# A change to a kernel

A Trainium2 kernel in raw Bass. Each change is traced through the code before it is run; then its result is given, and at the end why.

## The inputs

From the reference program:

~~~python
kernel_name = 'mk_adaln_d1_jaxref_r4_0a29e5'
_drawn_inputs = setup_inputs
def setup_inputs(seed: int=0):
    np.random.seed(seed)
    _w = jnp.asarray
    def _L0_attn_setup():
        import jax, jax.numpy as jnp
        import numpy as np
        B, C, L = (64, 128, 1024)
        key = jax.random.key(seed)
        x = jax.random.normal(key, (B, C, L), dtype=jnp.float32)
        return {'x': x}
    _L0_attn_in = _L0_attn_setup()
    def _L0_ffn_setup():
        import jax, jax.numpy as jnp
        import numpy as np
        D_MODEL = 1024
        D_FF = 2752
        key = jax.random.key(seed)
        k1, k2, k3, k4 = jax.random.split(key, 4)
        x = jax.random.normal(k1, (2, 512, D_MODEL), dtype=jnp.float32)
        W_gate = jax.random.normal(k2, (D_FF, D_MODEL), dtype=jnp.float32) * D_MODEL ** (-0.5)
        W_up = jax.random.normal(k3, (D_FF, D_MODEL), dtype=jnp.float32) * D_MODEL ** (-0.5)
        W_down = jax.random.normal(k4, (D_MODEL, D_FF), dtype=jnp.float32) * D_FF ** (-0.5)
        return {'x': x, 'W_gate': W_gate, 'W_up': W_up, 'W_down': W_down}
    _L0_ffn_in = _L0_ffn_setup()
    _L0_c = _w((lambda *s: np.random.randn(*s).astype(np.float32) * 0.05)(2, 1024))
    _L0_wmod = _w((lambda *s: np.random.randn(*s).astype(np.float32) * 0.05)(1024, 6 * 1024) * 1024 ** (-0.5))
    _d = {'L0_attn_x': _L0_attn_in['x'], 'L0_ffn_W_gate': _L0_ffn_in['W_gate'], 'L0_ffn_W_up': _L0_ffn_in['W_up'], 'L0_ffn_W_down': _L0_ffn_in['W_down'], 'L0_c': _L0_c, 'L0_wmod': _L0_wmod}
    _x0 = _d['L0_attn_x']
    _d['L0_attn_x'] = jax.random.normal(jax.random.fold_in(jax.random.key(seed), 1), (2, 2048, 1024), dtype=_x0.dtype)
    del _x0
    return _d
def setup_inputs(seed=0):
    import zlib
    import numpy as np
    out = dict(_drawn_inputs(seed))
    spreads = {}
    factors = {}
    for name, (base, spread) in spreads.items():
        noise = np.random.default_rng([zlib.crc32(name.encode()), seed]).standard_normal(out[name].shape)
        drawn = base * np.exp(spread * noise) if base else spread * noise
        out[name] = jnp.asarray(drawn.astype(out[name].dtype))
    for name, factor in factors.items():
        out[name] = (out[name] * factor).astype(out[name].dtype)
    return out
~~~

## The kernel

This version passes the check below. Parts that the changes do not touch are left out, as marked.

~~~python
import numpy as np
import concourse.bass as bass
from concourse import mybir
from concourse.alu_op_type import AluOpType as ALU
F32 = mybir.dt.float32
F32R = mybir.dt.float32r
ACT = mybir.ActivationFunctionType
P = 128
NB = 2
D = 1024
C = 2048
F = 2752
KD = D // P
CC = 256
T = NB * CC
NCH = C // CC
NPAIR = NCH // 2
NMOD = 6
FT = F // P
TAIL = F - FT * P
assert 2 * TAIL == P
HALF0 = (FT + 1) // 2
# ... lines 23 to 29 left out
NDN = 2 * KD
NSLOT = NGU + NDN
P_DN0 = HALF0
P_GU1 = P_DN0 + KD
# ... lines 34 to 53 stand in the diff
    h_lo = sb("h_lo", [HT, T], F32R, 54 * K)
# ... lines 55 to 65 stand in the diff
    def small(name, shape, dt=F32):
        size = int(np.prod(shape)) * 4
        t = sb(name, shape, dt, at[0])
# ... lines 69 to 84 stand in the diff
    cb1 = small("cb1", [NB, KD])
    gate_a = small("gate_a", [2, NB, KD])
    gate_t = small("gate_t", [2, NB, KD])
    score = small("score", [NB, NB, KD])
    prob = small("prob", [NB, NB, KD])
    tmp = [small(f"tmp{i}", [NB, KD]) for i in range(5)]
# ... lines 91 to 120 stand in the diff
    gu_bank_free, y_bank_free = sem("gu_bank_free"), sem("y_bank_free")
    silu_done, h_hi_done, h_ready = sem("silu_done"), sem("h_hi_done"), sem("h_ready")
# ... lines 123 to 129 stand in the diff
        return ap[:, None, :].broadcast_to([P, n, T])
    def tok(ap):
        return ap.rearrange("p k b c -> p k (b c)")
    def kind_of(p):
# ... lines 134 to 143 left out
    for first, end in ((0, 2), (2, P_DN0), (P_DN0, P_GU1), (P_GU1, P_TAIL), (P_TAIL, P_DN1), (P_DN1, P_DN1 + 1), (P_DN1 + 1, NSLOT)):
# ... lines 145 to 148 left out
    def steps(eng, one):
        for first, n, per in STEPS:
# ... lines 151 to 154 left out
            else:
                one(first, 0)
    block = nc.Block()
    with block as block:
# ... lines 159 to 194 stand in the diff
                if not (isinstance(e, int) and e == 0 and isinstance(ahead, int) and p < 2):
                    sp.wait_ge(lo_ready, e * NSLOT + ahead + (p - 1))
                if kind == "gu":
                    src = wgu[bass.ds(ahead + n, 1), :, :]
                elif kind == "tail":
                    src = wgut[0:1, :, :]
# ... lines 201 to 206 stand in the diff
                m = p - P_DN1
                sp.wait_ge(y_bank_free, e * NDN + ahead + (2 + KD + m + 1))
                sp.dma_start(out[bass.ds(e, 1), :, bass.ds((ahead + m) * T, T)].rearrange("o p t -> (o p) t"),
                             acc[:, bass.ds(ahead + m, 1), :, :].rearrange("p o b c -> p (o b c)")).then_inc(out_stored, 16)
            def chunk(e, last):
                def one(p, ahead):
# ... lines 213 to 216 left out
                    if p == 1 and not last:
                        sp.wait_ge(next_free, e + 1)
                        sp.dma_start(x2_next[:].rearrange("p k b c -> p (k b c)"),
                                     x[bass.ds(e + 1, 1), :, :].rearrange("o p w -> (o p) w")).then_inc(next_x, 16)
                        sp.dma_start(stat1.rearrange("p s t -> p (s t)"),
                                     stats_dram[bass.ds(e + 1, 1), :, :].rearrange("o s t -> o (s t)").broadcast_to(
# ... lines 223 to 229 stand in the diff
            sp.wait_ge(out_stored, 16 * KD * NCH)
        @block.gpsimd
# ... lines 232 to 249 stand in the diff
                                ins.then_inc(presum_ready, 1)
            chain0 = NPAIR * 2 * (per_half - 1)
            def chunk(e, first):
                count = [0]
                total = chunk_links
                def pause(sem_, value):
                    pool.wait_ge(sem_, value)
                    pool.sem_inc(pool_passed, 1)
                def link(ins):
                    ins.then_inc(pool_chain, 1)
                    count[0] += 1
                    pause(pool_chain, e * total + (chain0 + count[0]))
                if not first:
# ... lines 263 to 265 left out
                        if k < KD - 1:
                            ins.then_inc(acc_ready, 1)
                    link(ins)
                    pool.nop().then_inc(acc_ready, 1)
# ... lines 270 to 276 stand in the diff
                    link(g.tensor_tensor(hk[:, k, :], hk[:, k, :], stat1[:, 1, :], ALU.mult))
                    for n in range(NB):
                        cols = slice(n * CC, (n + 1) * CC)
                        g.tensor_scalar(pool_u[:, cols], h_next[:, k, n, :], coef[:, 0, n, k:k + 1],
# ... lines 281 to 292 left out
                    else:
                        g.tensor_tensor(pool_acc, pool_acc, xk[:, k, :], ALU.add).then_inc(sum2_ready, 1)
                pool.wait_ge(mean2_ready, e + 1)
                for k in range(KD):
# ... lines 297 to 299 left out
                    else:
                        link(g.tensor_tensor(pool_sq, hk[:, k, :], hk[:, k, :], ALU.mult))
                        ins = g.tensor_tensor(pool_acc, pool_acc, pool_sq, ALU.add)
                        if k < KD - 1:
                            link(ins)
                        else:
                            ins.then_inc(sq2_ready, 1)
# ... lines 307 to 322 left out
            pool.wait_ge(out_stored, (NCH - 1) * 16 * KD)
            for k in range(KD):
                g.tensor_copy(tok(acc)[:, k, :], tok(x2_next)[:, k, :]).then_inc(acc_ready, 1)
        @block.scalar
        def _(act):
            s = nc.scalar
# ... lines 329 to 374 stand in the diff
                act.wait_ge(raw_loaded[r], e * (8 * NSLOT) + 8 * ahead + (16 * (p // 2) + 16))
                if p >= 2:
                    act.wait_ge(slot_done, e * NSLOT + ahead + (p - 1))
                s.copy(w_hi[r][:, 0:size], w_raw[r][:, 0:size]).then_inc(hi_ready, 1)
            act.wait_ge(mod_done, NPART)
            split_hi(0, 0, 0)
            split_hi(1, 0, 0)
            def chunk(e, last):
                def one(p, ahead):
                    kind, n, _ = kind_of(p)
                    if kind != "dn":
                        rows = P if kind == "gu" else TAIL
                        act.wait_ge(slot_done, e * NSLOT + ahead + (p + 1))
                        act.wait_ge(gu_bank_free, e * NGU + ahead + (n + 1))
                        s.activation(sg[n % 2][0:rows, :], ps_gate[n % 2][0:rows, :], ACT.Silu).then_inc(silu_done, 1)
                    if not (last and p + 2 >= NSLOT):
                        split_hi(p + 2, ahead, e)
                    if p == P_GU1 - 1 and not last:
                        act.wait_ge(stat2_mm, e * 2 + 1)
                        s.mul(mean2, ps_mean2, 1.0 / D).then_inc(mean2_ready, 1)
                    if p == P_TAIL - 2 and not last:
                        act.wait_ge(stat2_mm, e * 2 + 2)
                        s.activation(std2, ps_var2, ACT.Sqrt, bias=eps_t[:, 0:1], scale=1.0 / D).then_inc(std2_ready, 1)
                    if p == P_DN1 and not last:
                        act.wait_ge(h_next_ready, e + 1)
                        for k in range(KD):
                            s.copy(xn_hi[:, k, :], tok(h_next)[:, k, :]).then_inc(xn_hi_ready, 1)
                steps(act, one)
            with act.Fori(0, NCH - 1) as e:
                chunk(e, False)
            chunk(NCH - 1, True)
        @block.vector
# ... lines 407 to 462 stand in the diff
            v.tensor_tensor(w1, sa, xs[:, 0:2], ALU.mult)
            v.tensor_tensor(w2, sa, sa, ALU.mult)
            v.tensor_tensor(w3[:, 0], ca1[:, 1], xs[:, 4], ALU.mult)
            link(v.tensor_tensor(w3[:, 1], ca1[:, 1], xs[:, 1], ALU.mult))
# ... lines 467 to 478 left out
            for m in range(NB):
                ins = v.tensor_tensor(score[:, :, m], score[:, :, m], w0, ALU.subtract)
# ... lines 481 to 485 left out
            for m in range(NB):
                ins = v.tensor_tensor(prob[:, :, m], prob[:, :, m], w1, ALU.mult)
            link(ins)
            ga = gate_a[:, 0]
            for n in range(NB):
                v.scalar_tensor_tensor(att[:, n, n], prob[:, n, n], 1.0, ga[:, n], ALU.add, ALU.mult)
                ins = v.tensor_tensor(att[:, n, 1 - n], prob[:, n, 1 - n], ga[:, n], ALU.mult)
            link(ins)
            for n in range(NB):
# ... lines 495 to 497 left out
                ins = v.tensor_tensor(w3[:, n], att[:, n, 1 - n], sa[:, 1 - n], ALU.mult)
            link(ins)
            v.tensor_tensor(coef[:, 2], w2, w3, ALU.add).then_inc(coef_ready, 1)
            dve.wait_ge(coef_ready, 1)
# ... lines 502 to 529 stand in the diff
            dve.sem_inc(acc_ready, KD)
            def split_lo(p, ahead, e):
                _, _, size = kind_of(p % NSLOT)
                r = p % 2
                dve.wait_ge(hi_ready, e * NSLOT + ahead + (p + 1))
                v.tensor_tensor(w_lo[r][:, 0:size], w_raw[r][:, 0:size], w_hi[r][:, 0:size].bitcast(F32),
                                ALU.subtract).then_inc(lo_ready, 1)
            split_lo(0, 0, 0)
            split_lo(1, 0, 0)
            def chunk(e, last):
                def one(p, ahead):
                    kind, n, _ = kind_of(p)
                    if kind == "gu":
# ... lines 543 to 551 left out
                        v.tensor_tensor(h_lo[:, tile, :].rearrange("p o t -> p (o t)"), prod[:],
                                        h_hi[:, tile, :].rearrange("p o t -> p (o t)").bitcast(F32),
                                        ALU.subtract).then_inc(h_ready, 1)
                    elif kind == "tail":
# ... lines 556 to 562 left out
                        v.tensor_tensor(h_hi[TAIL:P, HT - 1, :], prod[0:TAIL, :], h_hi[0:TAIL, HT - 1, :].bitcast(F32),
                                        ALU.subtract).then_inc(h_ready, 1)
                    else:
# ... lines 566 to 569 left out
                        for b in range(NB):
                            tile = acc[:, bass.ds(ahead + m, 1), b, :].rearrange("p o c -> p (o c)")
                            ins = v.scalar_tensor_tensor(tile, ps_y[n % 2][:, b * CC:(b + 1) * CC],
# ... lines 573 to 575 left out
                        split_lo(p + 2, ahead, e)
                    if p == P_TAIL - 2 and not last:
                        dve.wait_ge(std2_ready, e + 1)
                        v.reciprocal(rstd2, std2).then_inc(rstd2_ready, 1)
# ... lines 580 to 588 stand in the diff
            chunk(NCH - 1, True)
        @block.tensor
        def _(pe):
# ... lines 592 to 638 stand in the diff
                ins.then_inc(slot_done, 1)
            def down(p, ahead, e):
                _, n, _ = kind_of(p)
                half = n // KD
                r = p % 2
                bank = ps_y[n % 2]
# ... lines 645 to 660 left out
            def loop(slot, first, n, e):
                with pe.Fori(0, n // 2) as i:
                    for u in range(2):
                        slot(first + u, 2 * i, e)
# ... lines 665 to 671 stand in the diff
                    mm(ps_mean2, ones[:], pool_acc, start=True, stop=True).then_inc(stat2_mm, 1)
                loop(gate_up, P_GU1, HALF1 - 1, e)
                if not last:
                    pe.wait_ge(sq2_ready, e + 1)
                    mm(ps_var2, ones[:], pool_acc, start=True, stop=True).then_inc(stat2_mm, 1)
# ... lines 677 to 686 left out
def kernel(L0_attn_x, L0_ffn_W_gate, L0_ffn_W_up, L0_ffn_W_down, L0_c, L0_wmod):
    import concourse.bacc as bacc
    from concourse.bass_utils import run_bass_kernel_spmd
    xin, wg, wu, wd, c, wmod = (np.asarray(a) for a in (L0_attn_x, L0_ffn_W_gate, L0_ffn_W_up, L0_ffn_W_down, L0_c, L0_wmod))
# ... lines 691 to 695 left out
    halves = [np.stack(blocks[:HALF0]), np.stack(blocks[HALF0:])]
    dn = np.stack([h.reshape(HT, P, KD, P).transpose(2, 1, 0, 3) for h in halves])
    arrays = {
        "x": chunks_of(xin),
        "wgu": np.ascontiguousarray(gu).reshape(FT, P, GU),
# ... lines 701 to 706 stand in the diff
    args = [nc.dram_tensor(n, a.shape, mybir.dt.from_np(a.dtype), kind="ExternalInput").ap() for n, a in arrays.items()]
    out = nc.dram_tensor("out", (NCH, P, KD * T), F32, kind="ExternalOutput").ap()
    build(nc, *args, out)
# ... lines 710 to 712 left out
~~~

## The check

Each version is built for the chip and then run in the instruction-level simulator with its race detector on. The run must end, and the outputs must be finite and agree with the reference within bounds. A version can fail by a data race, a semaphore race, a deadlock, NaN or inf, wrong values, a read of memory that it has not written, or a refusal by the build. The simulator fills memory that was never written with NaN and refuses most reads of bytes that still belong to an earlier tile.

## Change 1, to the kernel above

~~~diff
--- before.py
+++ after.py
@@ -34,20 +34,26 @@
 P_TAIL = P_GU1 + HALF1
 P_DN1 = P_TAIL + 1
 assert NSLOT == P_DN1 + KD and NSLOT % 2 == 0 and NGU % 2 == 0
-WPART = 512
+WPART = 256
 NPART = NMOD * D // WPART
 LPP = WPART // P
-SQ_RING = 4
+WM_RING = 3
+WM_BODY = 6
+TSL = T // P
+SQ_PER = 2
+NSQ = KD // SQ_PER
+PRE = KD // 2
+assert NPAIR % 2 == 0 and WM_BODY % WM_RING == 0 and WM_BODY * NPAIR // 2 * 2 == NPART and NMOD % 2 == 0
 EPS = 1e-5
 GATE_MIN = 0.25
 SCORE_SCALE = float(np.float32(1.0) / np.sqrt(np.float32(C)))
-def build(nc, x, wgu, wgut, wdn, cT, wmod, out):
+def build(nc, x, wgu, wgut, wdn, cT, eye, wmod, out):
     base = (nc.sbuf_base + 63) // 64 * 64
     K = 1024
     def sb(name, shape, dt, at):
         return nc.alloc_sbuf_tensor_at(name, [P] + shape, dt, offset=base + at)
-    xbuf = [sb("xbuf0", [2, KD, NB, CC], F32, 76 * K), sb("xbuf1", [2, KD, NB, CC], F32, 0)]
-    dbuf = sb("dbuf", [2, KD, NB, CC], F32, 32 * K)
+    xbuf = [sb("xbuf0", [2, KD, NB, CC], F32, 32 * K), sb("xbuf1", [2, KD, NB, CC], F32, 64 * K)]
+    dbuf = [sb("dbuf0", [2, KD, NB, CC], F32, 96 * K), sb("dbuf1", [2, KD, NB, CC], F32, 0)]
     x2_next = sb("x2_next", [KD, NB, CC], F32, 0)
     h_next = sb("h_next", [KD, NB, CC], F32, 16 * K)
     h_hi = sb("h_hi", [HT, T], F32R, 32 * K)
@@ -55,11 +61,12 @@
     xn_hi = sb("xn_hi", [KD, T], F32R, 76 * K)
     xn_lo = sb("xn_lo", [KD, T], F32R, 92 * K)
     acc = sb("acc", [KD, NB, CC], F32, 108 * K)
-    wm = [sb(f"wm{r}", [KD, WPART], F32, (124 + 16 * r) * K)  for r in range(2)]
+    wm = [sb(f"wm{r}", [KD, WPART], F32, (128 + 8 * r) * K) for r in range(WM_RING)]
     w_hi = [sb(f"w_hi{r}", [GU], F32R, (124 + 8 * r) * K) for r in range(2)]
     w_lo = [sb(f"w_lo{r}", [GU], F32R, (140 + 8 * r) * K) for r in range(2)]
     w_raw = [sb(f"w_raw{r}", [GU], F32, (156 + 8 * r) * K) for r in range(2)]
-    sq = sb("sq", [SQ_RING, T], F32, 172 * K)
+    mean = sb("mean", [2, 2, T], F32, 164 * K)
+    sq = sb("sq", [2, SQ_PER, T], F32, 172 * K)
     sg = [sb(f"sg{r}", [T], F32, (172 + 2 * r) * K) for r in range(2)]
     prod = sb("prod", [T], F32, 176 * K)
     at = [180 * K]
@@ -69,16 +76,21 @@
         at[0] += (size + 31) // 32 * 32
         return t
     presum = small("presum", [2, T])
-    std = small("std", [2, T])
-    rstd = small("rstd", [2, T])
-    mean_row = small("mean_row", [2, T])
+    rstd = small("rstd", [2, 2, T])
+    scratch = small("scratch", [2, T])
     junk_a = small("junk_a", [2, 2, CC])
     junk_v = small("junk_v", [2, 2, CC])
     ones = small("ones", [P])
+    ident = small("ident", [P])
+    std_col = small("std_col", [2, 2, TSL])
+    r_col = small("r_col", [2, 2, TSL])
+    std2_col = small("std2_col", [TSL])
+    r2_col = small("r2_col", [TSL])
     ct = small("ct", [KD, NB])
     silu_c = small("silu_c", [KD, NB])
     eps_t = small("eps_t", [1])
-    part = [small(f"part{u}", [5, KD]) for u in range(2)]
+    part = small("part", [2, 5, KD])
+    sums = small("sums", [2, 5, KD])
     xs = small("xs", [5, KD])
     mod = small("mod", [NMOD, NB, KD])
     ca1 = small("ca1", [NB, KD])
@@ -91,30 +103,30 @@
     att = small("att", [NB, NB, KD])
     coef = small("coef", [3, NB, KD])
     pool_u, pool_v = presum[:, 0, :], presum[:, 1, :]
-    pool_acc = mean_row[:, 0, :]
-    pool_sq = mean_row[:, 1, :]
+    pool_acc, pool_sq = scratch[:, 0, :], scratch[:, 1, :]
     stat1 = junk_a[:].rearrange("p r h c -> p r (h c)")
-    mean2 = std[:, 1, :]
-    std2 = std[:, 0, :]
-    rstd2 = rstd[:, 0, :]
+    mean2, std2, rstd2 = rstd[:, 0, 0, :], rstd[:, 0, 1, :], rstd[:, 1, 0, :]
+    x_0, xhat_0, u_0, d_0 = xbuf[1][:, 0], dbuf[1][:, 0], xbuf[0][:, 0], xbuf[0][:, 1]
     assert base + at[0] <= nc.sbuf_usable_end, (base + at[0], nc.sbuf_usable_end)
     ps = nc.alloc_psum_tensor("ps", [P, 8, T], F32)
-    ps_mean, ps_var, ps_mod = [ps[:, 0, :], ps[:, 1, :]], [ps[:, 2, :], ps[:, 3, :]], ps[:, 4, :]
+    ps_mean, ps_rstd = [ps[:, 0, :], ps[:, 1, :]], [ps[:, 2, :], ps[:, 3, :]]
+    ps_mod, ps_var = [ps[:, 4, :], ps[:, 5, :]], [ps[:, 6, 0:TSL], ps[:, 7, 0:TSL]]
     ps_gate, ps_up, ps_y = [ps[:, 0, :], ps[:, 1, :]], [ps[:, 2, :], ps[:, 3, :]], [ps[:, 4, :], ps[:, 5, :]]
     ps_mean2, ps_var2 = ps[:, 6, :], ps[:, 7, :]
     stats_dram = nc.dram_tensor("stats", [NCH, 2, T], F32, kind="Internal").ap()
     sem = nc.alloc_semaphore
-    c_loaded, eps_ready, ones_ready = sem("c_loaded"), sem("eps_ready"), sem("ones_ready")
+    c_loaded, eye_loaded, eps_ready, ones_ready = sem("c_loaded"), sem("eye_loaded"), sem("eps_ready"), sem("ones_ready")
     x_loaded = [[sem(f"x_loaded{u}{h}") for h in range(2)] for u in range(2)]
-    presum_ready, mean_mm, mean_row_ready = sem("presum_ready"), sem("mean_mm"), sem("mean_row_ready")
+    presum_ready, mean_mm, mean_ready = sem("presum_ready"), sem("mean_mm"), sem("mean_ready")
     centred, sq_ready, sq_used = sem("centred"), sem("sq_ready"), sem("sq_used")
-    std_ready, rstd_ready, stats_saved = sem("std_ready"), sem("rstd_ready"), sem("stats_saved")
+    std_ready, r_col_ready, rstd_mm, rstd_ready = sem("std_ready"), sem("r_col_ready"), sem("rstd_mm"), sem("rstd_ready")
+    mean_saved, rstd_saved = ([sem(f"{w}_saved{u}") for u in range(2)] for w in ("mean", "rstd"))
     xhat_ready, sqsum_done, cross_done = sem("xhat_ready"), sem("sqsum_done"), sem("cross_done")
-    wm_loaded = [sem(f"wm_loaded{r}") for r in range(2)]
+    wm_loaded = [sem(f"wm_loaded{r}") for r in range(WM_RING)]
     silu_ready, mod_done = sem("silu_ready"), sem("mod_done")
-    zeroed = sem("zeroed")
+    sums_ready = sem("sums_ready")
     shifted, exp_done, coef_ready = sem("shifted"), sem("exp_done"), sem("coef_ready")
-    u0_ready, x20_ready, d20_ready, h20_ready = sem("u0_ready"), sem("x20_ready"), sem("d20_ready"), sem("h20_ready")
+    u0_ready, x20_ready, d20_ready, t20_ready = sem("u0_ready"), sem("x20_ready"), sem("d20_ready"), sem("t20_ready")
     dve_chain, pool_chain, pool_passed = sem("dve_chain"), sem("pool_chain"), sem("pool_passed")
     raw_loaded = [sem(f"raw_loaded{r}") for r in range(2)]
     hi_ready, lo_ready, slot_done = sem("hi_ready"), sem("lo_ready"), sem("slot_done")
@@ -123,7 +135,9 @@
     xn_hi_ready, xn_ready = sem("xn_hi_ready"), sem("xn_ready")
     next_free, next_x, next_stat = sem("next_free"), sem("next_x"), sem("next_stat")
     acc_ready, out_stored = sem("acc_ready"), sem("out_stored")
-    sum2_ready, sq2_ready, stat2_mm, mean20_mm = sem("sum2_ready"), sem("sq2_ready"), sem("stat2_mm"), sem("mean20_mm")
+    sum2_ready, sq2_ready, stat2_mm = sem("sum2_ready"), sem("sq2_ready"), sem("stat2_mm")
+    mean20_mm, std20_ready, r20_ready, rstd20_mm = (
+        sem("mean20_mm"), sem("std20_ready"), sem("r20_ready"), sem("rstd20_mm"))
     mean2_ready, std2_ready, rstd2_ready, h_next_ready = (
         sem("mean2_ready"), sem("std2_ready"), sem("rstd2_ready"), sem("h_next_ready"))
     def bc(ap, n):
@@ -159,36 +173,25 @@
         @block.sync
         def _(sp):
             def load_part(w):
-                if w >= 2:
-                    sp.wait_ge(mod_done, w - 1)
-                sp.dma_start(wm[w % 2][:], wmod[w]).then_inc(wm_loaded[w % 2], 16)
+                if w >= WM_RING:
+                    sp.wait_ge(mod_done, w - WM_RING + 1)
+                sp.dma_start(wm[w % WM_RING][:], wmod[w]).then_inc(wm_loaded[w % WM_RING], 16)
             def load_pair(a):
                 if a >= 2:
-                    sp.wait_ge(centred, 2 * (a - 1))
+                    sp.wait_ge(centred, 4 * (a - 1))
                 chunk = 2 * ((a + 1) % NPAIR)
                 for h in range(2):
                     sp.dma_start(tok(xbuf[a % 2][:, h]), x[chunk + h].rearrange("p (k t) -> p k t", k=KD)).then_inc(
                         x_loaded[a % 2][h], 16)
-            def save_stats(a):
-                chunk = 2 * ((a + 1) % NPAIR)
-                sp.wait_ge(mean_row_ready, 2 * (a + 1))
-                sp.dma_start(stats_dram[chunk:chunk + 2, 0, :].rearrange("(o h) t -> o h t", o=1),
-                             mean_row[0:1, :, :]).then_inc(stats_saved, 16)
-                sp.wait_ge(rstd_ready, 2 * (a + 1))
-                sp.dma_start(stats_dram[chunk:chunk + 2, 1, :].rearrange("(o h) t -> o h t", o=1),
-                             rstd[0:1, :, :]).then_inc(stats_saved, 16)
+            load_pair(0)
             sp.dma_start(ct[:], cT).then_inc(c_loaded, 16)
-            load_pair(0)
-            load_part(0)
-            load_part(1)
-            load_pair(1)
-            per_pair = NPART // NPAIR
-            for a in range(NPAIR):
-                for w in range(2 + per_pair * a, min(NPART, 2 + per_pair * (a + 1))):
+            sp.dma_start(ident[:], eye).then_inc(eye_loaded, 16)
+            for a in range(1, NPAIR):
+                load_pair(a)
+                for w in range(WM_RING * (a - 1), WM_RING * a):
                     load_part(w)
-                save_stats(a)
-                if a + 2 < NPAIR:
-                    load_pair(a + 2)
+            for w in range(WM_RING * (NPAIR - 1), NPART):
+                load_part(w)
             def load_slot(p, ahead, e):
                 kind, n, size = kind_of(p % NSLOT)
                 r = p % 2
@@ -201,6 +204,9 @@
                 else:
                     src = wdn[bass.ds(ahead + n, 1), :, :]
                 sp.dma_start(w_raw[r][:, 0:size], src.rearrange("o p w -> (o p) w")).then_inc(raw_loaded[r], 16)
+            for u in range(2):
+                sp.wait_ge(mean_saved[u], 16 + 16 * (NPAIR // 2))
+                sp.wait_ge(rstd_saved[u], 16 + 16 * (NPAIR // 2))
             load_slot(0, 0, 0)
             load_slot(1, 0, 0)
             def store(p, ahead, e):
@@ -223,7 +229,6 @@
                                          [P, 2 * T])).then_inc(next_stat, 16)
                 steps(sp, one)
                 store(NSLOT - 1, 0, e)
-            sp.wait_ge(stats_saved, 32 * NPAIR)
             with sp.Fori(0, NCH - 1) as e:
                 chunk(e, False)
             chunk(NCH - 1, True)
@@ -232,18 +237,18 @@
         def _(pool):
             g = nc.gpsimd
             g.memset(ones[:], 1.0).then_inc(ones_ready, 1)
-            per_half = KD - 1
+            per_half = PRE - 1
             with pool.Fori(0, NPAIR // 2) as t:
                 for u in range(2):
                     for h in range(2):
                         done = t * (4 * (per_half - 1)) + (2 * u + h) * (per_half - 1)
                         pool.wait_ge(x_loaded[u][h], t * 16 + 16)
-                        pool.wait_ge(mean_mm, t * 4 + 2 * u)
+                        pool.wait_ge(mean_mm, t * 4 + (2 * u + h + 1))
                         xk = tok(xbuf[u][:, h])
-                        for k in range(1, KD):
+                        for k in range(1, PRE):
                             ins = g.tensor_tensor(presum[:, h, :], xk[:, 0, :] if k == 1 else presum[:, h, :], xk[:, k, :],
                                                   ALU.add)
-                            if k < KD - 1:
+                            if k < PRE - 1:
                                 ins.then_inc(pool_chain, 1)
                                 pool.wait_ge(pool_chain, done + k)
                             else:
@@ -270,7 +275,7 @@
                     pool.nop().then_inc(next_free, 1)
                 pool.wait_ge(next_x, e * 16 + 16)
                 pool.wait_ge(next_stat, e * 16 + 16)
-                pool.wait_ge(xn_ready, e + 1)
+                pool.wait_ge(xn_ready, e * KD + KD)
                 hk, xk = tok(h_next), tok(x2_next)
                 for k in range(KD):
                     link(g.tensor_tensor(hk[:, k, :], xk[:, k, :], stat1[:, 0, :], ALU.subtract))
@@ -329,46 +334,88 @@
             act.wait_ge(c_loaded, 16)
             s.activation(silu_c[:], ct[:], ACT.Silu).then_inc(silu_ready, 1)
             act.wait_ge(eps_ready, 1)
+            for u in range(2):
+                act.sem_inc(mean_saved[u], 16)
+                act.sem_inc(rstd_saved[u], 16)
+            act.sem_inc(mean_ready, 2)
+            act.sem_inc(std_ready, 2)
+            act.sem_inc(rstd_ready, 2)
+            act.sem_inc(sqsum_done, 4 * KD)
             with act.Fori(0, NPAIR // 2) as t:
-                for u in range(2):
-                    for h in range(2):
-                        act.wait_ge(centred, t * 4 + (2 * u + h + 1))
-                        act.wait_ge(stats_saved, t * 64 + 32 * u)
-                        s.mul(mean_row[0:1, h, :], ps_mean[h][0:1, :], 1.0 / D).then_inc(mean_row_ready, 1)
-                        for k in range(KD):
-                            n = (2 * u + h) * KD + k
-                            if n >= SQ_RING:
-                                act.wait_ge(sq_used, t * (4 * KD) + (n - SQ_RING + 1))
-                            else:
-                                act.wait_ge(sq_used, t * (4 * KD))
-                            s.activation(sq[:, n % SQ_RING, :], tok(dbuf[:, h])[:, k, :], ACT.Square).then_inc(sq_ready, 1)
-                    for h in range(2):
-                        act.wait_ge(sq_used, t * (4 * KD) + (2 * u + h + 1) * KD)
-                        s.activation(std[:, h, :], ps_var[h], ACT.Sqrt, bias=eps_t[:, 0:1], scale=1.0 / D).then_inc(
-                            std_ready, 1)
-                    for k in range(KD):
+                def copy_mean(u, h):
+                    act.wait_ge(mean_mm, t * 4 + (2 * u + h + 3))
+                    act.wait_ge(mean_saved[u], t * 16 + 16)
+                    s.mul(mean[:, u, h, :], ps_mean[h], 1.0 / D).then_inc(mean_ready, 1)
+                def save(u, which, rows, ready, saved):
+                    act.wait_ge(ready, t * 4 + (2 * u + 4))
+                    chunk = t * 4 + 2 if u == 0 else t * -4 + 4
+                    s.dma_start(stats_dram[bass.ds(chunk, 2), which, :].rearrange("(o h) t -> o h t", o=1),
+                                rows[0:1, u]).then_inc(saved[u], 16)
+                def square(u, h, js):
+                    i = 2 * u + h
+                    for j in js:
+                        act.wait_ge(centred, t * 8 + (2 * i + j * 2 // NSQ + 1))
+                        act.wait_ge(sq_used, t * (4 * NSQ) + (i * NSQ + j + 1))
+                        s.activation(sq[:, j % 2], tok(dbuf[u][:, h])[:, j * SQ_PER:(j + 1) * SQ_PER, :], ACT.Square).then_inc(
+                            sq_ready, 1)
+                def root(u, h):
+                    act.wait_ge(sq_used, t * (4 * NSQ) + ((2 * u + h + 1) * NSQ + 2))
+                    s.activation(std_col[:, u, h], ps_var[h], ACT.Sqrt, bias=eps_t[:, 0:1], scale=1.0 / D).then_inc(
+                        std_ready, 1)
+                def spread(u, h):
+                    act.wait_ge(rstd_mm, t * 4 + (2 * u + h + 1))
+                    act.wait_ge(rstd_saved[u], t * 16 + 16)
+                    s.copy(rstd[:, u, h, :], ps_rstd[h]).then_inc(rstd_ready, 1)
+                def square_sums(u, ks):
+                    for k in ks:
                         for b in range(NB):
-                            act.wait_ge(xhat_ready, t * (4 * KD) + (2 * u * KD + NB * k + b + 1))
-                            act.wait_ge(sqsum_done, t * (4 * KD) + max(0, 2 * u * KD + NB * k + b - 1))
-                            s.activation(junk_a[:, b], dbuf[:, :, k, b, :], ACT.Square,
-                                         accum_out=part[u][:, 2 + b, k:k + 1]).then_inc(sqsum_done, 1)
+                            n = 2 * u * KD + NB * k + b
+                            act.wait_ge(xhat_ready, t * (4 * KD) + (n + 1))
+                            act.wait_ge(sqsum_done, t * (4 * KD) + (4 * KD + n - 1))
+                            s.activation(junk_a[:, b], dbuf[u][:, :, k, b, :], ACT.Square,
+                                         accum_out=part[:, u, 2 + b, k:k + 1]).then_inc(sqsum_done, 1)
+                first, second = range(NSQ // 2), range(NSQ // 2, NSQ)
+                copy_mean(0, 0)
+                for u, h in ((0, 0), (0, 1), (1, 0), (1, 1)):
+                    square(u, h, first)
+                    if h == 0:
+                        copy_mean(u, 1)
+                        save(u, 0, mean, mean_ready, mean_saved)
+                    elif u == 0:
+                        copy_mean(1, 0)
+                    else:
+                        spread(0, 0)
+                        spread(0, 1)
+                    square(u, h, second)
+                    root(u, h)
+                save(0, 1, rstd, rstd_ready, rstd_saved)
+                square_sums(0, range(KD // 2))
+                spread(1, 0)
+                spread(1, 1)
+                save(1, 1, rstd, rstd_ready, rstd_saved)
+                square_sums(0, range(KD // 2, KD))
+                square_sums(1, range(KD))
             act.wait_ge(shifted, 1)
             s.activation(prob[:], score[:], ACT.Exp).then_inc(exp_done, 1)
             act.wait_ge(coef_ready, 1)
             for k in range(KD):
                 for n in range(NB):
-                    ins = s.activation(xbuf[1][:, 1, k, n, :], dbuf[:, 0, k, n, :], ACT.Identity,
+                    ins = s.activation(u_0[:, k, n, :], xhat_0[:, k, n, :], ACT.Identity,
                                        bias=coef[:, 2, n, k:k + 1], scale=coef[:, 0, n, k:k + 1])
                 ins.then_inc(u0_ready, 1)
-            act.wait_ge(d20_ready, 1)
+            for j in range(NSQ):
+                n = NCH * NSQ + j
+                act.wait_ge(d20_ready, 1 + j * 2 // NSQ)
+                act.wait_ge(sq_used, n + 1)
+                s.activation(sq[:, j % 2], tok(d_0)[:, j * SQ_PER:(j + 1) * SQ_PER, :], ACT.Square).then_inc(sq_ready, 1)
+            act.wait_ge(sq_used, (NCH + 1) * NSQ + 2)
+            s.activation(std2_col[:], ps_var[0], ACT.Sqrt, bias=eps_t[:, 0:1], scale=1.0 / D).then_inc(std20_ready, 1)
             for k in range(KD):
-                act.wait_ge(sq_used, NCH * KD + max(0, k - SQ_RING + 1))
-                s.activation(sq[:, k % SQ_RING, :], tok(dbuf[:, 1])[:, k, :], ACT.Square).then_inc(sq_ready, 1)
-            act.wait_ge(sq_used, (NCH + 1) * KD)
-            s.activation(std2, ps_var2, ACT.Sqrt, bias=eps_t[:, 0:1], scale=1.0 / D).then_inc(std_ready, 1)
-            for k in range(KD):
-                act.wait_ge(h20_ready, k + 1)
-                s.copy(xn_hi[:, k, :], tok(dbuf[:, 1])[:, k, :]).then_inc(xn_hi_ready, 1)
+                act.wait_ge(t20_ready, k + 1)
+                for n in range(NB):
+                    ins = s.activation(xn_hi[:, k, n * CC:(n + 1) * CC], d_0[:, k, n, :], ACT.Identity,
+                                       bias=mod[:, 3, n, k:k + 1])
+                ins.then_inc(xn_hi_ready, 1)
             def split_hi(p, ahead, e):
                 _, _, size = kind_of(p % NSLOT)
                 r = p % 2
@@ -407,56 +454,74 @@
         def _(dve):
             v = nc.vector
             v.memset(eps_t[:], EPS).then_inc(eps_ready, 1)
-            v.memset(xs[:], 0.0).then_inc(zeroed, 1)
-            v.memset(part[1][:], 0.0).then_inc(zeroed, 1)
-            dve.wait_ge(zeroed, 2)
+            v.memset(sums[:], 0.0).then_inc(sums_ready, 1)
+            v.memset(part[:], 0.0).then_inc(sums_ready, 1)
+            dve.sem_inc(cross_done, 2 * KD)
+            dve.wait_ge(sums_ready, 2)
             with dve.Fori(0, NPAIR // 2) as t:
+                def centre(u, h, halves=(0, 1)):
+                    i = 2 * u + h
+                    dve.wait_ge(mean_ready, t * 4 + (i + 3))
+                    dve.wait_ge(sqsum_done, t * (4 * KD) + 2 * KD * (u + 1))
+                    dve.wait_ge(cross_done, t * (2 * KD) + KD * (u + 1))
+                    for q in halves:
+                        ks = slice(q * KD // 2, (q + 1) * KD // 2)
+                        v.tensor_tensor(tok(dbuf[u][:, h])[:, ks], tok(xbuf[u][:, h])[:, ks], bc(mean[:, u, h, :], KD // 2),
+                                        ALU.subtract).then_inc(centred, 1)
+                def invert(u, h):
+                    dve.wait_ge(std_ready, t * 4 + (2 * u + h + 3))
+                    v.reciprocal(r_col[:, u, h], std_col[:, u, h]).then_inc(r_col_ready, 1)
+                def normalise(u, k):
+                    for b in range(NB):
+                        v.scalar_tensor_tensor(dbuf[u][:, :, k, b, :], dbuf[u][:, :, k, b, :], 1.0,
+                                               rstd[:, u, :, b * CC:(b + 1) * CC], ALU.mult, ALU.mult,
+                                               accum_out=part[:, u, b, k:k + 1]).then_inc(xhat_ready, 1)
+                def cross(u, k):
+                    n = KD * u + k
+                    dve.wait_ge(xhat_ready, t * (4 * KD) + NB * (n + 1))
+                    dve.wait_ge(cross_done, t * (2 * KD) + (2 * KD + n - 1))
+                    v.tensor_tensor_reduce(junk_v[:, k % 2], dbuf[u][:, :, k, 0, :], dbuf[u][:, :, k, 1, :], 1.0, 0.0, ALU.mult,
+                                           ALU.add, accum_out=part[:, u, 4, k:k + 1]).then_inc(cross_done, 1)
+                centre(0, 0)
+                centre(0, 1)
+                centre(1, 0)
+                invert(0, 0)
+                centre(1, 1, (0,))
+                invert(0, 1)
+                centre(1, 1, (1,))
+                dve.wait_ge(sums_ready, t + 2)
+                v.tensor_tensor(sums[:], sums[:], part[:], ALU.add).then_inc(sums_ready, 1)
+                dve.wait_ge(sums_ready, t + 3)
                 for u in range(2):
-                    dve.wait_ge(sqsum_done, t * (4 * KD) + 2 * KD * u)
-                    dve.wait_ge(cross_done, t * (2 * KD) + KD * u)
-                    for h in range(2):
-                        dve.wait_ge(mean_mm, t * 4 + (2 * u + h + 1))
-                        v.scalar_tensor_tensor(tok(dbuf[:, h]), bc(ps_mean[h], KD), -1.0 / D, tok(xbuf[u][:, h]),
-                                               ALU.mult, ALU.add).then_inc(centred, 1)
-                    v.tensor_tensor(xs[:], xs[:], part[1 - u][:], ALU.add).then_inc(zeroed, 1)
-                    for h in range(2):
-                        dve.wait_ge(std_ready, t * 4 + (2 * u + h + 1))
-                        dve.wait_ge(stats_saved, t * 64 + 32 * u)
-                        v.reciprocal(rstd[:, h, :], std[:, h, :]).then_inc(rstd_ready, 1)
-                    dve.wait_ge(rstd_ready, t * 4 + (2 * u + 2))
-                    def cross(k):
-                        dve.wait_ge(xhat_ready, t * (4 * KD) + (2 * u * KD + NB * (k + 1)))
-                        dve.wait_ge(cross_done, t * (2 * KD) + max(0, KD * u + k - 1))
-                        v.tensor_tensor_reduce(junk_v[:, k % 2], dbuf[:, :, k, 0, :], dbuf[:, :, k, 1, :], 1.0, 0.0, ALU.mult,
-                                               ALU.add, accum_out=part[u][:, 4, k:k + 1]).then_inc(cross_done, 1)
+                    dve.wait_ge(rstd_ready, t * 4 + (2 * u + 4))
                     for k in range(KD):
-                        for b in range(NB):
-                            v.scalar_tensor_tensor(dbuf[:, :, k, b, :], dbuf[:, :, k, b, :], 1.0,
-                                                   rstd[:, :, b * CC:(b + 1) * CC], ALU.mult, ALU.mult,
-                                                   accum_out=part[u][:, b, k:k + 1]).then_inc(xhat_ready, 1)
+                        normalise(u, k)
                         if k:
-                            cross(k - 1)
-                    cross(KD - 1)
+                            cross(u, k - 1)
+                        if u == 0 and k in (1, 2):
+                            invert(1, k - 1)
+                    cross(u, KD - 1)
             links = [0]
             def link(ins):
                 ins.then_inc(dve_chain, 1)
                 links[0] += 1
                 dve.wait_ge(dve_chain, links[0])
-            dve.wait_ge(mod_done, NPART)
-            link(v.tensor_copy(mod[:], ps_mod[:, 0:NMOD * KD * NB].rearrange("p (i k b) -> p i b k", i=NMOD, k=KD)))
-            v.tensor_scalar(ca1[:], mod[:, 1], 1.0, None, ALU.add)
-            v.tensor_scalar(cb1[:], mod[:, 4], 1.0, None, ALU.add)
-            for j in range(2):
-                ins = v.tensor_scalar(gate_t[:, j], mod[:, 3 * j + 2], 0.0, 2.0, ALU.is_ge, ALU.mult)
-            link(ins)
-            link(v.tensor_scalar(gate_t[:], gate_t[:], -1.0, None, ALU.add))
-            for j in range(2):
-                ins = v.tensor_tensor(gate_a[:, j], mod[:, 3 * j + 2], gate_t[:, j], ALU.mult)
-            link(ins)
-            link(v.scalar_tensor_tensor(gate_a[:], gate_a[:], GATE_MIN, gate_t[:], ALU.max, ALU.mult))
-            dve.wait_ge(sqsum_done, NPAIR * 2 * KD)
-            dve.wait_ge(cross_done, NPAIR * KD)
-            link(v.tensor_tensor(xs[:], xs[:], part[1][:], ALU.add))
+            half = NMOD // 2
+            def modulation(j):
+                scale1 = (ca1, cb1)[j]
+                dve.wait_ge(mod_done, (j + 1) * NPART // 2)
+                link(v.tensor_copy(mod[:, half * j:half * (j + 1)],
+                                   ps_mod[j][:, 0:half * KD * NB].rearrange("p (i k b) -> p i b k", i=half, k=KD)))
+                v.tensor_scalar(scale1[:], mod[:, half * j + 1], 1.0, None, ALU.add)
+                link(v.tensor_scalar(gate_t[:, j], mod[:, half * j + 2], 0.0, 2.0, ALU.is_ge, ALU.mult))
+                link(v.tensor_scalar(gate_t[:, j], gate_t[:, j], -1.0, None, ALU.add))
+                link(v.tensor_tensor(gate_a[:, j], mod[:, half * j + 2], gate_t[:, j], ALU.mult))
+                link(v.scalar_tensor_tensor(gate_a[:, j], gate_a[:, j], GATE_MIN, gate_t[:, j], ALU.max, ALU.mult))
+            modulation(0)
+            dve.wait_ge(sqsum_done, (NPAIR + 2) * 2 * KD)
+            dve.wait_ge(cross_done, (NPAIR + 2) * KD)
+            link(v.tensor_tensor(sums[:], sums[:], part[:], ALU.add))
+            link(v.tensor_tensor(xs[:], sums[:, 0], sums[:, 1], ALU.add))
             sa = mod[:, 0]
             w0, w1, w2, w3, w4 = (t_[:] for t_ in tmp)
             v.tensor_tensor(w0, ca1[:], xs[:, 2:4], ALU.mult)
@@ -502,28 +567,36 @@
             for k in range(KD):
                 dve.wait_ge(u0_ready, k + 1)
                 for n in range(NB):
-                    ins = v.scalar_tensor_tensor(xbuf[1][:, 1, k, n, :], dbuf[:, 0, k, 1 - n, :], coef[:, 1, n, k:k + 1],
-                                                 xbuf[1][:, 1, k, n, :], ALU.mult, ALU.add)
+                    ins = v.scalar_tensor_tensor(u_0[:, k, n, :], xhat_0[:, k, 1 - n, :], coef[:, 1, n, k:k + 1],
+                                                 u_0[:, k, n, :], ALU.mult, ALU.add)
                 link(ins)
-                v.tensor_tensor(acc[:, k], xbuf[1][:, 1, k], xbuf[1][:, 0, k], ALU.add).then_inc(x20_ready, 1)
+                v.tensor_tensor(acc[:, k], u_0[:, k], x_0[:, k], ALU.add).then_inc(x20_ready, 1)
             dve.wait_ge(x20_ready, KD)
             v.nop().then_inc(next_free, 1)
+            modulation(1)
             dve.wait_ge(mean20_mm, 1)
-            v.scalar_tensor_tensor(tok(dbuf[:, 1]), bc(ps_mean2, KD), -1.0 / D, tok(acc), ALU.mult, ALU.add).then_inc(
-                d20_ready, 1)
-            dve.wait_ge(std_ready, 2 * NPAIR + 1)
-            dve.wait_ge(stats_saved, 32 * NPAIR)
-            link(v.reciprocal(rstd2, std2))
+            for q in range(2):
+                ks = slice(q * KD // 2, (q + 1) * KD // 2)
+                v.scalar_tensor_tensor(tok(d_0)[:, ks], bc(ps_mean2, KD // 2), -1.0 / D, tok(acc)[:, ks], ALU.mult,
+                                       ALU.add).then_inc(d20_ready, 1)
+            dve.wait_ge(std20_ready, 1)
+            v.reciprocal(r2_col[:], std2_col[:]).then_inc(r20_ready, 1)
+            dve.wait_ge(rstd20_mm, 1)
+            def low(k):
+                dve.wait_ge(xn_hi_ready, k + 1)
+                for n in range(NB):
+                    cols = slice(n * CC, (n + 1) * CC)
+                    ins = v.scalar_tensor_tensor(xn_lo[:, k, cols], d_0[:, k, n, :], mod[:, 3, n, k:k + 1],
+                                                 xn_hi[:, k, cols].bitcast(F32), ALU.add, ALU.subtract)
+                ins.then_inc(xn_ready, 1)
             for k in range(KD):
-                link(v.tensor_tensor(tok(dbuf[:, 1])[:, k, :], tok(dbuf[:, 1])[:, k, :], rstd2, ALU.mult))
                 for n in range(NB):
-                    ins = v.tensor_scalar(dbuf[:, 1, k, n, :], dbuf[:, 1, k, n, :], cb1[:, n, k:k + 1],
-                                          mod[:, 3, n, k:k + 1], ALU.mult, ALU.add)
-                ins.then_inc(h20_ready, 1)
-            for k in range(KD):
-                dve.wait_ge(xn_hi_ready, k + 1)
-                ins = v.tensor_tensor(xn_lo[:, k, :], tok(dbuf[:, 1])[:, k, :], xn_hi[:, k, :].bitcast(F32), ALU.subtract)
-            ins.then_inc(xn_ready, 1)
+                    ins = v.scalar_tensor_tensor(d_0[:, k, n, :], d_0[:, k, n, :], cb1[:, n, k:k + 1],
+                                                 ps_rstd[0][:, n * CC:(n + 1) * CC], ALU.mult, ALU.mult)
+                ins.then_inc(t20_ready, 1)
+                if k:
+                    low(k - 1)
+            low(KD - 1)
             dve.sem_inc(gu_bank_free, 2)
             dve.sem_inc(y_bank_free, 2)
             dve.sem_inc(h_ready, 1)
@@ -580,9 +653,8 @@
                     if p == P_DN1 and not last:
                         for k in range(KD):
                             dve.wait_ge(xn_hi_ready, e * KD + (KD + k + 1))
-                            ins = v.tensor_tensor(xn_lo[:, k, :], tok(h_next)[:, k, :], xn_hi[:, k, :].bitcast(F32),
-                                                  ALU.subtract)
-                        ins.then_inc(xn_ready, 1)
+                            v.tensor_tensor(xn_lo[:, k, :], tok(h_next)[:, k, :], xn_hi[:, k, :].bitcast(F32),
+                                            ALU.subtract).then_inc(xn_ready, 1)
                 steps(dve, one)
             with dve.Fori(0, NCH - 1) as e:
                 chunk(e, False)
@@ -592,47 +664,84 @@
             mm = nc.tensor.matmul
             pe.wait_ge(ones_ready, 1)
             pe.wait_ge(silu_ready, 1)
-            per_pair = NPART // NPAIR
+            pe.wait_ge(eye_loaded, 16)
+            pe.sem_inc(mean_mm, 2)
+            pe.sem_inc(sq_used, 2)
+            def modulate(r, bank, col):
+                for l in range(LPP):
+                    for k in range(KD):
+                        ins = mm(bank[:, bass.ds(col + l * NB, NB)], wm[r][:, k, l * P:(l + 1) * P], silu_c[:, k, :],
+                                 start=k == 0, stop=k == KD - 1)
+                ins.then_inc(mod_done, 1)
+            def sum_squares(bank, t, i):
+                for j in range(NSQ):
+                    pe.wait_ge(sq_ready, t * (4 * NSQ) + (i * NSQ + j + 1))
+                    for k in range(SQ_PER):
+                        for c in range(TSL):
+                            ins = mm(bank[:, c:c + 1], sq[:, j % 2, k, c * P:(c + 1) * P], ones[:, 0:1],
+                                     start=j == k == c == 0, stop=j == NSQ - 1 and k == SQ_PER - 1 and c == TSL - 1)
+                    ins.then_inc(sq_used, 1)
+                return ins
+            def spread(bank, col):
+                for c in range(TSL):
+                    ins = mm(bank[:, c * P:(c + 1) * P], col[:, c:c + 1].broadcast_to([P, P]), ident[:], start=True, stop=True)
+                return ins
             with pe.Fori(0, NPAIR // 2) as t:
-                for u in range(2):
+                def means(u, h):
+                    i = 2 * u + h
+                    pe.wait_ge(x_loaded[u][h], t * 16 + 16)
+                    pe.wait_ge(mean_ready, t * 4 + (i + 1))
+                    for k in range(PRE, KD):
+                        mm(ps_mean[h], ones[:], tok(xbuf[u][:, h])[:, k, :], start=k == PRE, stop=False)
+                    pe.wait_ge(presum_ready, t * 4 + (i + 1))
+                    mm(ps_mean[h], ones[:], presum[:, h, :], start=False, stop=True).then_inc(mean_mm, 1)
+                def variances(u, h):
+                    pe.wait_ge(std_ready, t * 4 + (2 * u + h + 1))
+                    sum_squares(ps_var[h], t, 2 * u + h)
+                def rows(u):
                     for h in range(2):
-                        pe.wait_ge(presum_ready, t * 4 + (2 * u + h + 1))
-                        pe.wait_ge(centred, t * 4 + 2 * u)
-                        pe.wait_ge(mean_row_ready, t * 4 + 2 * u)
-                        mm(ps_mean[h], ones[:], presum[:, h, :], start=True, stop=True).then_inc(mean_mm, 1)
-                    for h in range(2):
-                        pe.wait_ge(std_ready, t * 4 + 2 * u)
-                        for k in range(KD):
-                            n = (2 * u + h) * KD + k
-                            pe.wait_ge(sq_ready, t * (4 * KD) + (n + 1))
-                            mm(ps_var[h], ones[:], sq[:, n % SQ_RING, :], start=k == 0, stop=k == KD - 1).then_inc(sq_used, 1)
-                    for j in range(per_pair):
-                        w = per_pair * u + j
-                        r = w % 2
-                        pe.wait_ge(wm_loaded[r], t * (16 * per_pair) + (16 * (w // 2) + 16))
-                        for l in range(LPP):
-                            for k in range(KD):
-                                col = t * (2 * per_pair * LPP * NB) + (w * LPP + l) * NB
-                                ins = mm(ps_mod[:, bass.ds(col, NB)], wm[r][:, k, l * P:(l + 1) * P], silu_c[:, k, :],
-                                         start=k == 0, stop=k == KD - 1)
-                        ins.then_inc(mod_done, 1)
+                        i = 2 * u + h
+                        pe.wait_ge(r_col_ready, t * 4 + (i + 1))
+                        pe.wait_ge(rstd_ready, t * 4 + (i + 1))
+                        spread(ps_rstd[h], r_col[:, u, h]).then_inc(rstd_mm, 1)
+                def parts(j0):
+                    for j in range(j0, j0 + WM_BODY // 3):
+                        pe.wait_ge(wm_loaded[j % WM_RING], t * (16 * (WM_BODY // WM_RING)) + (16 * (j // WM_RING) + 16))
+                        modulate(j % WM_RING, ps_mod[0], t * (WM_BODY * LPP * NB) + j * LPP * NB)
+                means(0, 0)
+                means(0, 1)
+                variances(0, 0)
+                means(1, 0)
+                variances(0, 1)
+                means(1, 1)
+                rows(0)
+                parts(0)
+                variances(1, 0)
+                variances(1, 1)
+                parts(WM_BODY // 3)
+                rows(1)
+                parts(2 * WM_BODY // 3)
+            with pe.Fori(0, NPART // 2 // WM_RING) as t:
+                for r in range(WM_RING):
+                    pe.wait_ge(wm_loaded[r], t * 16 + (16 * (NPART // 2 // WM_RING) + 16))
+                    modulate(r, ps_mod[1], t * (WM_RING * LPP * NB) + r * LPP * NB)
             for k in range(KD):
                 pe.wait_ge(x20_ready, k + 1)
                 ins = mm(ps_mean2, ones[:], tok(acc)[:, k, :], start=k == 0, stop=k == KD - 1)
             ins.then_inc(mean20_mm, 1)
-            for k in range(KD):
-                pe.wait_ge(sq_ready, NCH * KD + k + 1)
-                mm(ps_var2, ones[:], sq[:, k % SQ_RING, :], start=k == 0, stop=k == KD - 1).then_inc(sq_used, 1)
+            sum_squares(ps_var[0], NPAIR // 2, 0)
+            pe.wait_ge(r20_ready, 1)
+            spread(ps_rstd[0], r2_col[:]).then_inc(rstd20_mm, 1)
             def gate_up(p, ahead, e):
                 kind, n, _ = kind_of(p)
                 r = p % 2
-                if p < P_DN0:
-                    pe.wait_ge(xn_ready, e + 1)
                 pe.wait_ge(lo_ready, e * NSLOT + ahead + (p + 1))
                 pe.wait_ge(gu_bank_free, e * NGU + ahead + (n + 1))
                 for j, bank in enumerate((ps_gate[n % 2], ps_up[n % 2]) if kind == "gu" else (ps_gate[n % 2],)):
                     for k in range(KD):
                         w = slice((j * KD + k) * P, (j * KD + k + 1) * P)
+                        if p == 0 and j == 0:
+                            pe.wait_ge(xn_ready, e * KD + (k + 1))
                         mm(bank, w_hi[r][:, w], xn_hi[:, k, :], start=k == 0, stop=False)
                         mm(bank, w_hi[r][:, w], xn_lo[:, k, :], start=False, stop=False)
                         ins = mm(bank, w_lo[r][:, w], xn_hi[:, k, :], start=False, stop=k == KD - 1)
@@ -665,7 +774,8 @@
                 if n % 2:
                     slot(first + n - 1, 0, e)
             def chunk(e, last):
-                loop(gate_up, 0, HALF0, e)
+                gate_up(0, 0, e)
+                loop(gate_up, 1, HALF0 - 1, e)
                 loop(down, P_DN0, KD, e)
                 if not last:
                     pe.wait_ge(sum2_ready, e + 1)
@@ -701,6 +811,7 @@
         "wgut": np.ascontiguousarray(gut).reshape(1, P, GUT),
         "wdn": np.ascontiguousarray(dn).reshape(NDN, P, DN),
         "cT": np.ascontiguousarray(c.reshape(NB, KD, P).transpose(2, 1, 0)),
+        "eye": np.eye(P, dtype=np.float32),
         "wmod": np.ascontiguousarray(wmod.reshape(KD, P, NPART, WPART).transpose(2, 1, 0, 3)),
     }
     nc = bacc.Bacc("TRN2", target_bir_lowering=False, num_devices=1)
~~~

### Trace

1. Inventory, in diff order.
 - Constants: WPART 256 (NPART 24, LPP 2), WM_RING 3, SQ_PER 2, NSQ 4, PRE 4, TSL 4.
 - SBUF map: xbuf0 32–64K, xbuf1 64–96K, dbuf0 96–128K, dbuf1 0–32K, wm 128–152K, mean 164–172K, sq 172–180K; new small tiles.
 - PSUM: ps_mean banks 0,1; ps_rstd 2,3; ps_mod 4,5; ps_var now the first 4 columns of banks 6,7. ps_mean2/ps_var2 stay on banks 6/7.
 - SP: load order, waits on mean_saved and rstd_saved. Pool: shorter presum, xn_ready counts.
 - ACT: copies means, saves rows by its own DMA, squares in pairs, spreads rstd; new prologue for chunk 0.
 - DVE: halves of centring, column reciprocals, sums, modulation in two parts, chunk-0 tail.
 - PE: means, column variances, row spreading, parts; chunk-0 statistics; xn_ready per k. Host: `eye`.

2. Mean counters. `pe.sem_inc(mean_mm, 2)` and `act.sem_inc(mean_ready, 2)` bias the counts. For i=0, t=0 Pool needs mean_mm 1, PE needs mean_ready 1, ACT needs mean_mm 3, which is the first real matmul. For i=2 PE needs mean_ready 3, so copy 0 has left bank 0. For i=0, t=1 it needs 5, so copies 0 to 2 are done, and copy 2 was the last on bank 0. Pool sums k 0–3, PE adds k 4–7 and then presum, so the mean is complete. Pool's chain reaches 8 per trip, 16 in all, equal to chain0 = 4·2·2.

3. Squares. Does the two-slot sq buffer hold? `act.wait_ge(sq_used, t * (4 * NSQ) + (i * NSQ + j + 1))` with bias 2 means square number n needs n−2 consumed. `centred` rises by 2 per (u,h); j=0,1 need 2i+1 and j=2,3 need 2i+2, matching the k halves. The root waits for (i+1)·4+2, which is every square of i. This closes on the counts.

4. Column variances in one bank: `start=j == k == c == 0` is true once. The Trainium skill's PSUM page states that a starting matmul clears the written bits of the whole 2 KiB bank on its quadrants, so columns 1–3 overwrite first and accumulate afterwards. The page calls one start on the first matmul, with disjoint columns, a sound idiom. Output is [128,1] per column; the result is right.

5. Deadlock in the first trip? DVE centre(1,0) needs mean_ready 5, from ACT's copy_mean(1,0), which needs mean_mm 5; PE issues means(1,0) after variances(0,0), whose squares need centre(0,0) only. DVE centre(1,1) needs copy_mean(1,1), which needs means(1,1), placed before rows(0). rows(0) needs invert(0,1), placed after centre(1,1) first half. ACT's square(1,0,second) waits for variances(1,0), after rows(0) and parts(0). Parts 0–2 load before load_pair(2), which needs centred 4; part 3 needs mod_done 1. Every wait has a producer ahead of it. No cycle.

6. Modulation counts. Twelve parts of four columns fill 48 columns of bank 4, then bank 5. In the second loop ring slot r first needs 80 = its fifth load, w=12+r. `dve.wait_ge(mod_done, (j + 1) * NPART // 2)` gives 12 and 24. DVE reads bank 4 while PE writes bank 5: different banks.

7. Row saves. Chunks are 2, 6 for u=0 and 4, 0 for u=1, matching the load order. mean_saved goes 16, 32, 48; SP waits for 16+16·2=48 before w_raw1 (164–172K) overwrites mean. Closed.

8. Part sums. At t, `sums` adds the previous trip's `part` after sqsum_done 32t+32 and cross_done 16t+16; `sums_ready` t+3 finishes before normalise rewrites part. The last add waits for 96 and 48: the bias plus all increments.

9. Chunk-0 second norm. Here ps_var2 has been replaced by `ps_var[0]`. Addresses: `ps_var = [ps[:, 6, 0:TSL], ...]` and `ps_mean2, ps_var2 = ps[:, 6, :], ps[:, 7, :]`. So PE's `sum_squares(ps_var[0], NPAIR // 2, 0)` writes columns 0–3 of bank 6, exactly where ps_mean2 lies. Who still reads ps_mean2? DVE's loop runs twice: `bc(ps_mean2, KD // 2)` for q=0 and again for q=1, each incrementing d20_ready.

10. Can the write come before the second read is done? ACT waits `act.wait_ge(d20_ready, 1 + j * 2 // NSQ)`: for j=0 and j=1 the value is 1, met by q=0 alone. The sq_used wait is 33, met by the old loop (2+32=34). ACT squares and raises sq_ready to 33. PE waits `t * (4 * NSQ) + (i * NSQ + j + 1)` = 33, and then issues the starting matmul into ps[:, 6, 0:1], then columns 1–3, and the same again for the second k and for j=1. PE's only earlier relevant wait is x20_ready; it does not wait for d20_ready 2. Only at j=2 does ACT demand d20_ready 2, after PE may already have written for j=0 and j=1.

11. Does anything else order q=1 before the write? The DVE queue puts q=1 after q=0, but d20_ready=1 shows only q=0's completion. q=1 is a pass over 4·512 elements with a PSUM operand, about 2 µs at one element a cycle. ACT's square covers 1024 elements, about 1 µs, so PE's write is likely to land inside q=1. Rows of q=1 would then subtract a sum of squares as the mean for tokens 0–3. Besides the overlapping bytes, the bank and quadrants are shared by a TensorE write and a VectorE read, which the Trainium skill's PSUM page names a collision. The removed code had no such overlap, since the variance went to bank 7 and ACT waited for one whole-tile d20_ready.

12. Remaining places. root for chunk 0 waits sq_used 38 = 2+36. The `spread` to bank 2 follows r20_ready; DVE reads ps_rstd[0] and later frees the gate/up banks by its own sem_inc. Each normalising instruction takes one PSUM tensor. xn_hi (76–92K) overlaps x_0's last tiles, whose reads precede mean20_mm. xn_ready reaches 8 per chunk, as Pool waits. The zero-step stationary operand in `spread` is a [P,1] column broadcast along the free dimension; with ident as the moving operand it gives col[n] in every row. The Trainium skill gives no refusal of such a step, so a small build risk remains.

13. Forecast: the loop counts agree, and no build fault shows in the printed lines. The unordered pair is PE's first write of ps_var[0] in bank 6 and DVE's q=1 read of ps_mean2, since ACT's first two squares wait only for d20_ready 1. The race detector should report it before the wrong values reach an output.

Verdict before the run: it fails with a data race (chance of passing: 5 in 100).

### Result

The version failed with a data race.

~~~text
PsumBankConflict: PSUM bank conflict (core 0): PE WRITE(ps) and the earlier DVE READ(ps) both use PSUM bank 6, partitions 0-31, and nothing orders them: the earlier instruction is DVE instruction #234 and engine PE is only synchronized with DVE instructions through #233.
Prior Instruction I-2804 : DVE TensorScalarPtr out=[dt.float32@xbuf0_49_set+6144:[[8192, 128], [1, 2048]]] in=[dt.float32@ps_set+3072:[[4096, 128], [0, 4], [1, 512]], -0.0009765625, dt.float32@acc_59_set+2048:[[4096, 128], [1, 2048]]] op0=AluOpType.mult reverse0=False op1=AluOpType.add reverse1=False apply_transpose=False is_tensor_scalar_addr=False is_scalar_tensor_tensor=True is_tensor_tensor_scan=False negate_second_output=False  update:S[d20_ready]++1
Current Instruction I-4300 :  PE Matmult wait:S[sq_ready]>=33 out=[dt.float32@ps_set+3072:[[4096, 128], [1, 1]]] in=[dt.float32@ones_79_set:[[128, 128], [1, 1]], dt.float32@sq_70_set:[[2048, 128], [1, 128]]] start_tensor_calc=True stop_tensor_calc=False tile_size=(128, 128) tile_position=(0, 0) 
~~~

## Trying a fix

Steps 9 to 11 found this fault. DVE #234 (I-2804) is the q=1 centring read of `ps_mean2`; I-4300 is PE's first `sum_squares(ps_var[0], NPAIR // 2, 0)` matmul, released by `sq_ready` 33. Both use bank 6. Bank 7, `ps_var[1]`, is idle then.

~~~diff
--- before.py
+++ after.py
@@ -410,5 +410,5 @@
                 s.activation(sq[:, j % 2], tok(d_0)[:, j * SQ_PER:(j + 1) * SQ_PER, :], ACT.Square).then_inc(sq_ready, 1)
             act.wait_ge(sq_used, (NCH + 1) * NSQ + 2)
-            s.activation(std2_col[:], ps_var[0], ACT.Sqrt, bias=eps_t[:, 0:1], scale=1.0 / D).then_inc(std20_ready, 1)
+            s.activation(std2_col[:], ps_var[1], ACT.Sqrt, bias=eps_t[:, 0:1], scale=1.0 / D).then_inc(std20_ready, 1)
             for k in range(KD):
                 act.wait_ge(t20_ready, k + 1)
@@ -730,5 +730,5 @@
                 ins = mm(ps_mean2, ones[:], tok(acc)[:, k, :], start=k == 0, stop=k == KD - 1)
             ins.then_inc(mean20_mm, 1)
-            sum_squares(ps_var[0], NPAIR // 2, 0)
+            sum_squares(ps_var[1], NPAIR // 2, 0)
             pe.wait_ge(r20_ready, 1)
             spread(ps_rstd[0], r2_col[:]).then_inc(rstd20_mm, 1)
~~~

Writer and reader both move to bank 7, so no variance matmul touches `ps_mean2`. PE waited for `r_col_ready` 8 in `rows(1)`, which follows ACT's last root of bank 7; `r20_ready` puts the new root before the later `ps_var2` write. No count or space changes. The remaining risk is a second fault in the later prologue or chunk loop that the first report hid. Chance of passing: 86 in 100.

The patched version passed the check.

The pass confirms that the variance and its root can sit in bank 7, and the check reports no second fault; the patched version was not run on a chip. The patch cures the fault, adds no wait and gives up nothing of the change; neither hunk was tested alone. The forecast's "no variance matmul touches `ps_mean2`" is too broad: `variances(u, 0)` still writes `ps_var[0]`, columns 0 to 3 of that bank, before `ps_mean2` is filled.

## Why change 1 failed

The rule is in the Trainium skill's PSUM page: a TensorE write and a VectorE read of one bank and quadrant must be ordered, whichever columns they touch. The chip raises an error and colliding reads mostly get wrong data. A chip is exposed wherever PE's write lands while the second half is still reading. Before change 1, `ps_var2` in bank 7 and one whole-tile `d20_ready` each protected these lines.

The trace in hindsight. Steps 9 to 11 decided it, and the run bore them out. The patched version, which keeps everything except the bank, settles the doubt of step 12: the build accepts the column broadcast as stationary operand. The durations in step 11 are estimates, not measured, and the report shows the missing order, not the wrong values that the step expects.

To carry over. When one instruction is split into halves that each raise a semaphore, and the consumer now starts after the first, check every bank the downstream chain writes against what the second half still reads, here `ps_var[0]` against `ps_mean2` in bank 6.
